# First raw-semaphore version of the whole macaron block: ternary FFN, softclamped causal attention, ternary FFN on five engines

A Trainium2 kernel in raw Bass, reviewed for correctness before it was run.

## The reference

~~~python
import numpy as np
import jax
import jax.numpy as jnp
def _softmax(x, axis=-1):
    return jax.nn.softmax(x, axis=axis)
def _gelu(x):
    return jax.nn.gelu(x, approximate=True)
def _silu(x):
    return jax.nn.silu(x)
def _sigmoid(x):
    return jax.nn.sigmoid(x)
def _layernorm(x, axis=-1, eps=1e-05):
    m = jnp.mean(x, axis=axis, keepdims=True)
    v = jnp.var(x, axis=axis, keepdims=True)
    return (x - m) / jnp.sqrt(v + eps)
def _scatter_add(tgt, idx, src, axis=0):
    return tgt.at[idx].add(src)
def _segment_sum(src, seg, n):
    return jax.ops.segment_sum(src, seg, n)
kernel_name = 'mk_macaron_d1_jaxref_r8_7b8f40'
def setup_inputs(seed: int=0):
    np.random.seed(seed)
    _w = jnp.asarray
    def _L0_attn_setup():
        import jax, jax.numpy as jnp
        import numpy as np
        B, N, D = (2, 256, 128)
        H, DH = (16, 64)
        SOFTCLAMP = 50.0
        SCALE = DH ** (-0.5)
        key = jax.random.key(seed)
        ks = jax.random.split(key, 5)
        std = D ** (-0.5)
        return {'x': jax.random.normal(ks[0], (B, N, D), dtype=jnp.float32), 'Wq': jax.random.normal(ks[1], (H * DH, D), dtype=jnp.float32) * std, 'Wk': jax.random.normal(ks[2], (H * DH, D), dtype=jnp.float32) * std, 'Wv': jax.random.normal(ks[3], (H * DH, D), dtype=jnp.float32) * std, 'Wo': jax.random.normal(ks[4], (D, H * DH), dtype=jnp.float32) * std}
    _L0_attn_in = _L0_attn_setup()
    def _L0_ffn_setup():
        import jax, jax.numpy as jnp
        import numpy as np
        EPS = 1e-08
        def _ternary_linear(x, w):
            alpha = jnp.mean(jnp.abs(w))
            w_t = jnp.sign(w) * (jnp.abs(w) > 0.5 * alpha).astype(w.dtype)
            w_q = w + jax.lax.stop_gradient(w_t - w)
            d = x.shape[-1]
            rms = jnp.sqrt(jnp.sum(x * x, axis=-1, keepdims=True)) / jnp.sqrt(jnp.asarray(d, x.dtype))
            x_norm = x / (rms + EPS)
            return jnp.einsum('bsd,fd->bsf', x_norm, w_q)
        key = jax.random.key(seed)
        k1, k2, k3 = jax.random.split(key, 3)
        d_model, d_ff = (128, 512)
        B, S = (4, 512)
        x = jax.random.normal(k1, (B, S, d_model), dtype=jnp.float32)
        w_up = jax.random.normal(k2, (d_ff, d_model), dtype=jnp.float32) * 0.02
        w_down = jax.random.normal(k3, (d_model, d_ff), dtype=jnp.float32) * 0.02
        return {'x': x, 'w_up': w_up, 'w_down': w_down}
    _L0_ffn_in = _L0_ffn_setup()
    _d = {'L0_attn_x': _L0_attn_in['x'], 'L0_attn_Wq': _L0_attn_in['Wq'], 'L0_attn_Wk': _L0_attn_in['Wk'], 'L0_attn_Wv': _L0_attn_in['Wv'], 'L0_attn_Wo': _L0_attn_in['Wo'], 'L0_ffn_w_up': _L0_ffn_in['w_up'], 'L0_ffn_w_down': _L0_ffn_in['w_down']}
    _x0 = _d['L0_attn_x']
    _d['L0_attn_x'] = jax.random.normal(jax.random.fold_in(jax.random.key(seed), 1), (1, 2048, 128), dtype=_x0.dtype)
    del _x0
    return _d
def reference(L0_attn_x, L0_attn_Wq, L0_attn_Wk, L0_attn_Wv, L0_attn_Wo, L0_ffn_w_up, L0_ffn_w_down):
    def _L0_attn_ref(x, Wq, Wk, Wv, Wo):
        import jax, jax.numpy as jnp
        import numpy as np
        B, N, D = (2, 256, 128)
        H, DH = (16, 64)
        SOFTCLAMP = 50.0
        SCALE = DH ** (-0.5)
        b, n, _ = x.shape
        q = jnp.einsum('bnd,fd->bnf', x, Wq).reshape(b, n, H, DH).transpose(0, 2, 1, 3)
        k = jnp.einsum('bnd,fd->bnf', x, Wk).reshape(b, n, H, DH).transpose(0, 2, 1, 3)
        v = jnp.einsum('bnd,fd->bnf', x, Wv).reshape(b, n, H, DH).transpose(0, 2, 1, 3)
        sim = jnp.einsum('bhid,bhjd->bhij', q, k) * SCALE
        sim = SOFTCLAMP * jnp.tanh(sim / SOFTCLAMP)
        causal = jnp.tril(jnp.ones((n, n), dtype=bool))
        sim = jnp.where(causal, sim, jnp.finfo(sim.dtype).min)
        attn = jax.nn.softmax(sim, axis=-1)
        out = jnp.einsum('bhij,bhjd->bhid', attn, v)
        out = out.transpose(0, 2, 1, 3).reshape(b, n, H * DH)
        return jnp.einsum('bnf,df->bnd', out, Wo)
    def _L0_ffn_ref(x, w_up, w_down):
        import jax, jax.numpy as jnp
        import numpy as np
        EPS = 1e-08
        def _ternary_linear(x, w):
            alpha = jnp.mean(jnp.abs(w))
            w_t = jnp.sign(w) * (jnp.abs(w) > 0.5 * alpha).astype(w.dtype)
            w_q = w + jax.lax.stop_gradient(w_t - w)
            d = x.shape[-1]
            rms = jnp.sqrt(jnp.sum(x * x, axis=-1, keepdims=True)) / jnp.sqrt(jnp.asarray(d, x.dtype))
            x_norm = x / (rms + EPS)
            return jnp.einsum('bsd,fd->bsf', x_norm, w_q)
        h = jax.nn.gelu(_ternary_linear(x, w_up), approximate=False)
        return _ternary_linear(h, w_down)
    x = L0_attn_x
    x = x + 0.5 * _L0_ffn_ref(_layernorm(x, axis=-1), L0_ffn_w_up, L0_ffn_w_down)
    x = x + _L0_attn_ref(_layernorm(x, axis=-1), L0_attn_Wq, L0_attn_Wk, L0_attn_Wv, L0_attn_Wo)
    x = x + 0.5 * _L0_ffn_ref(_layernorm(x, axis=-1), L0_ffn_w_up, L0_ffn_w_down)
    return x
_drawn_inputs = setup_inputs
def setup_inputs(seed=0):
    import zlib
    import numpy as np
    out = dict(_drawn_inputs(seed))
    spreads = {}
    factors = {}
    for name, (base, spread) in spreads.items():
        noise = np.random.default_rng([zlib.crc32(name.encode()), seed]).standard_normal(out[name].shape)
        drawn = base * np.exp(spread * noise) if base else spread * noise
        out[name] = jnp.asarray(drawn.astype(out[name].dtype))
    for name, factor in factors.items():
        out[name] = (out[name] * factor).astype(out[name].dtype)
    return out
~~~

## The kernel

A first version; none has passed the check yet.

The kernel runs the whole block with X resident in SBUF. It ternarises both FFN weights once, then runs FFN, 16-head attention two heads at a time, and FFN again. FFN activations and Q/K are split into high and low float32r parts so that fast matmuls keep fp32-like accuracy, with K2 holding the half-swapped copy of K1 for the cross terms. Attention is a rotated software pipeline over 40 causal units per head pair, with projection, denominator and output jobs slotted onto two side PSUM banks, and hand-counted semaphores order every engine.

~~~python
from contextlib import ExitStack
import concourse.bass as bass
from concourse import mybir
ALU = mybir.AluOpType
ACT = mybir.ActivationFunctionType
F32 = mybir.dt.float32
F32R = mybir.dt.float32r
P = 128
CH = 512
TPC = CH // P
LEAD = 2
ROT = 4
def causal_units(chunks):
    units = []
    for c in reversed(range(chunks)):
        units += [(c, TPC * c + k, P * k) for k in range(TPC)]
        units += [(c, jt, 0) for jt in reversed(range(TPC * c))]
    return units
def bass_macaron_block(nc: bass.Bass, x, wq, wk, wv, wo, w_up, w_down, out):
    _, N, D = x.shape
    F = w_up.shape[0]
    HDH = wq.shape[0]
    DH = 64
    PAIRS = HDH // P
    TILES = N // P
    CHUNKS = N // CH
    FT = F // P
    LN_EPS, RMS_EPS = 1e-5, 1e-8
    SOFTCLAMP = 50.0
    SCALE = DH ** -0.5
    assert D == P and N % CH == 0 and HDH % P == 0 and P == 2 * DH and F % P == 0 and CHUNKS == 4
    UNITS_OF = causal_units(CHUNKS)
    UNITS = len(UNITS_OF)
    first_unit = {c: min(u for u, x_ in enumerate(UNITS_OF) if x_[0] == c) for c in range(CHUNKS)}
    last_unit = {c: max(u for u, x_ in enumerate(UNITS_OF) if x_[0] == c) for c in range(CHUNKS)}
    rank = {c: CHUNKS - 1 - c for c in range(CHUNKS)}
    diag_rank = {}
    for u, (c, jt, _) in enumerate(UNITS_OF):
        if jt >= TPC * c:
            diag_rank[u] = len(diag_rank) + 1
    DIAGS = len(diag_rank)
    JOBS = [
        (4, "K", 0, 0), (6, "V", 0, 0), (8, "Q", 0, 0), (10, "WT", 0, 1), (12, "WoT", 0, 0),
        (14, "K", 3, 1), (16, "V", 3, 1), (17, "den", 3, 0), (18, "Q", 3, 1), (20, "out", 3, 0),
        (21, "K", 2, 1), (23, "V", 2, 1), (27, "Q", 2, 1), (29, "den", 2, 0), (31, "out", 2, 0),
        (32, "K", 1, 1), (33, "V", 1, 1), (35, "Q", 1, 1), (37, "den", 1, 0), (39, "out", 1, 0),
        (41, "den", 0, 0), (43, "out", 0, 0),
    ]
    FIRST_JOBS = [(0, "WT", 0, 0)] + [(0, j, c, 0) for c in (3, 2, 1) for j in "KVQ"]
    LAST_JOBS = [j for j in JOBS if not j[3]]
    CHAIN = {"K": 1, "Q": 1, "den": 3}
    NJ, NFJ = len(JOBS), len(FIRST_JOBS)
    NC = sum(CHAIN.get(j[1], 0) for j in JOBS)
    NFC = sum(CHAIN.get(j[1], 0) for j in FIRST_JOBS)
    assert NJ % 2 == 0 and NFJ % 2 == 0
    with ExitStack() as ctx:
        def sb(name, shape, dt=F32):
            return ctx.enter_context(nc.sbuf_tensor(name, shape, dt))
        def sem(name):
            return ctx.enter_context(nc.semaphore(name))
        psum = ctx.enter_context(nc.psum_tensor("psum", [P, 8, CH], F32))
        ident = sb("ident", [P, P])
        ones = sb("ones", [P, P])
        X = sb("X", [P, TILES, D])
        w_up_nat = sb("w_up_nat", [P, FT, D])
        w_dn_nat = sb("w_dn_nat", [P, F])
        tern_neg = sb("tern_neg", [P, F])
        w_up_t = sb("w_up_t", [P, F], F32R)
        w_dn_t = sb("w_dn_t", [P, FT, D], F32R)
        abs_sum = sb("abs_sum", [P, 2])
        thr = sb("thr", [P, 4])
        stats = sb("stats", [P, TILES, 6])
        mv = sb("mv", [P, TILES, 2])
        root_in = sb("root_in", [P, 2, TILES])
        root_out = sb("root_out", [P, 2, TILES])
        small = sb("small", [P, TILES])
        scale_t = sb("scale_t", [P, TILES])
        xn = sb("xn", [P, 2, TPC, D])
        xaT = sb("xaT", [P, N])
        yT = sb("yT", [P, N])
        Qs = sb("Qs", [P, 2, N], F32R)
        K1 = sb("K1", [P, 2, N], F32R)
        K2 = sb("K2", [P, 2, N], F32R)
        V = sb("V", [P, TILES, P])
        clamped = sb("clamped", [P, 2, 2, CH])
        probs = sb("probs", [P, 4, 2, CH])
        psums = sb("psums", [P, 2, 2, CH])
        den_t = sb("den_t", [P, CH])
        den_r = sb("den_r", [P, CH // 32])
        den_b = sb("den_b", [P, CH])
        rden = sb("rden", [P, CH])
        OT = sb("OT", [P, 2, CH])
        raw_qkv = sb("raw_qkv", [P, 3, D])
        raw_o = sb("raw_o", [P, P])
        WT = sb("WT", [P, 3, P])
        WoT = sb("WoT", [P, D])
        xh = K1[:, 0, 0:2 * CH].rearrange("p (b n) -> p b n", b=2)
        xl = K1[:, 1, 0:2 * CH].rearrange("p (b n) -> p b n", b=2)
        hh = Qs[:, 0, :].rearrange("p (f n) -> p f n", f=FT)
        hl = Qs[:, 1, :].rearrange("p (f n) -> p f n", f=FT)
        h = probs[:, :, :, :].rearrange("p a b n -> p (a b) n").rearrange("p (b f) n -> p b f n", b=2)
        hsq = [clamped[:, :, :, :].rearrange("p a b n -> p (a b) n"), psums[:, :, :, :].rearrange("p a b n -> p (a b) n")]
        consts_ready = sem("consts_ready")
        x_loaded = [sem(f"x_loaded{c}") for c in range(CHUNKS)]
        ffn_w_loaded = sem("ffn_w_loaded")
        vstep = sem("vstep")
        gstep = sem("gstep")
        abs_summed = sem("abs_summed")
        thr_summed = sem("thr_summed")
        tern_ready = sem("tern_ready")
        tern_turned = sem("tern_turned")
        tern_stored = sem("tern_stored")
        root_asked = sem("root_asked")
        root_done = sem("root_done")
        xn_ready = sem("xn_ready")
        xn_turned = sem("xn_turned")
        xh_ready = sem("xh_ready")
        xl_ready = sem("xl_ready")
        up_done = sem("up_done")
        gelu_done = sem("gelu_done")
        sq_done = sem("sq_done")
        h_split = sem("h_split")
        down_done = sem("down_done")
        ss_done = sem("ss_done")
        yT_stored = sem("yT_stored")
        y_turned = sem("y_turned")
        x_updated = sem("x_updated")
        yT_cleared = sem("yT_cleared")
        xaT_stored = sem("xaT_stored")
        raw_loaded = sem("raw_loaded")
        raw_o_loaded = sem("raw_o_loaded")
        side_done = sem("side_done")
        side_taken = sem("side_taken")
        vchain = sem("vchain")
        k_swapped = sem("k_swapped")
        scored = sem("scored")
        clamp_done = sem("clamp_done")
        exp_done = sem("exp_done")
        masked = sem("masked")
        summed = sem("summed")
        pv_done = sem("pv_done")
        normed = sem("normed")
        out_stored = sem("out_stored")
        x_v = x[0].rearrange("(t p) d -> p t d", p=P)
        out_v = out[0].rearrange("(t p) d -> p t d", p=P)
        wqkv_rows = [w.rearrange("(a p) d -> a p d", p=P) for w in (wq, wk, wv)]
        wo_cols = wo.rearrange("d (a f) -> a d f", f=P)
        def S(slot):
            return psum[:, 2 * slot:2 * slot + 2, :]
        def O(q):
            return psum[:, 4 + q % 2, :]
        def side(i):
            return psum[:, 6 + i % 2, :]
        Y_BANK, SS_BANK = psum[:, 6, :], psum[:, 7, :]
        block = ctx.enter_context(nc.Block())
        @block.sync
        def _(sp):
            for c in range(CHUNKS):
                sp.dma_start(X[:, TPC * c:TPC * (c + 1), :], x_v[:, TPC * c:TPC * (c + 1), :]).then_inc(x_loaded[c], 16)
                if c == 0:
                    sp.dma_start(w_up_nat[:, :, :], w_up.rearrange("(t p) d -> p t d", p=P)).then_inc(ffn_w_loaded, 16)
                    sp.dma_start(w_dn_nat[:, :], w_down).then_inc(ffn_w_loaded, 16)
            def load_qkv(pair):
                for i, w in enumerate(wqkv_rows):
                    sp.dma_start(raw_qkv[:, i, :], w[pair]).then_inc(raw_loaded, 16)
            def swap_k(pair, c, taken):
                sp.wait_ge(side_taken, taken)
                sp.wait_ge(k_swapped, (pair * CHUNKS + rank[c]) * 32)
                cols = slice(CH * c, CH * (c + 1))
                sp.dma_start(K2[DH:P, :, cols].bitcast(F32), K1[0:DH, :, cols].bitcast(F32)).then_inc(k_swapped, 16)
                sp.dma_start(K2[0:DH, :, cols].bitcast(F32), K1[DH:P, :, cols].bitcast(F32)).then_inc(k_swapped, 16)
            load_qkv(0)
            sp.dma_start(raw_o[:, :], wo_cols[0]).then_inc(raw_o_loaded, 16)
            for i, (_, kind, c, _) in enumerate(FIRST_JOBS):
                if kind == "K":
                    swap_k(0, c, i + 1)
            def pair_loads(p, jobs):
                base = p * NJ + NFJ
                for i, (_, kind, c, nxt) in enumerate(jobs):
                    if kind == "K":
                        swap_k(p + 1 if nxt else p, c, base + i + 1)
                        if not nxt and p is not PAIRS - 1:
                            load_qkv(p + 1)
                    if kind == "WoT" and p is not PAIRS - 1:
                        sp.wait_ge(side_taken, base + i + 1)
                        sp.dma_start(raw_o[:, :], wo_cols[p + 1]).then_inc(raw_o_loaded, 16)
            with sp.Fori(0, PAIRS - 1) as p:
                pair_loads(p, JOBS)
            pair_loads(PAIRS - 1, LAST_JOBS)
            for c in range(CHUNKS):
                sp.wait_ge(x_updated, 2 * CHUNKS + 1 + c)
                sp.dma_start(out_v[:, TPC * c:TPC * (c + 1), :], X[:, TPC * c:TPC * (c + 1), :]).then_inc(out_stored, 16)
            sp.wait_ge(out_stored, 16 * CHUNKS)
        @block.tensor
        def _(pe):
            pe.wait_ge(consts_ready, 3)
            pe.wait_ge(abs_summed, 2)
            pe.matmul(SS_BANK[:, 0:2], ones[:, :], abs_sum[:, :], start=True, stop=True).then_inc(thr_summed, 1)
            pe.wait_ge(tern_ready, 2)
            for f in range(FT):
                pe.transpose(psum[:, 0, P * f:P * (f + 1)], w_up_nat[:, f, :], ident[:, :])
            for f in range(FT):
                last = pe.transpose(psum[:, 1, P * f:P * (f + 1)], w_dn_nat[:, P * f:P * (f + 1)], ident[:, :])
            last.then_inc(tern_turned, 1)
            pe.wait_ge(tern_stored, 2)
            def turn_xn(n, free):
                pe.wait_ge(xn_ready, n + 1)
                if free is not None:
                    pe.wait_ge(*free)
                for t in range(TPC):
                    last = pe.transpose(psum[:, n % 2, P * t:P * (t + 1)], xn[:, n % 2, t, :], ident[:, :])
                last.then_inc(xn_turned, 1)
            def ffn(k):
                b = CHUNKS * k
                def turn(c):
                    n = 2 * b + c
                    turn_xn(n, (xl_ready, b + c - 1) if c >= 2 else None)
                turn(0)
                for c in range(CHUNKS):
                    if c + 1 < CHUNKS:
                        turn(c + 1)
                    pe.wait_ge(xl_ready, b + c + 1)
                    pe.wait_ge(xh_ready, b + c + 1)
                    for f in range(FT):
                        if c > 0:
                            pe.wait_ge(gelu_done, FT * (b + c - 1) + f + 1)
                        bank = psum[:, 2 + f, :]
                        w = w_up_t[:, P * f:P * (f + 1)]
                        pe.matmul(bank, w, xh[:, c % 2, :], start=True, stop=False)
                        pe.matmul(bank, w, xl[:, c % 2, :], start=False, stop=True).then_inc(up_done, 1)
                    if c > 0:
                        down(b, c - 1)
                down(b, CHUNKS - 1)
                for c in range(CHUNKS):
                    turn_y(k, 2 * CHUNKS * k + c, c)
            def down(b, c):
                if c > 0:
                    pe.wait_ge(yT_stored, b + c)
                for f in range(FT):
                    pe.wait_ge(h_split, FT * (b + c) + f + 1)
                    w = w_dn_t[:, f, :]
                    pe.matmul(Y_BANK, w, hh[:, f, :], start=(f == 0), stop=False)
                    last = pe.matmul(Y_BANK, w, hl[:, f, :], start=False, stop=(f == FT - 1))
                last.then_inc(down_done, 1)
                pe.wait_ge(gstep, 3 * (b + c + 1))
                for t in range(TPC):
                    i = TPC * c + t
                    last = pe.matmul(SS_BANK[:, i:i + 1], hsq[c % 2][:, 0, P * t:P * (t + 1)], ones[:, 0:1],
                                     start=True, stop=True)
                last.then_inc(ss_done, 1)
            def turn_y(k, n, c):
                if k is not None:
                    pe.wait_ge(yT_stored, CHUNKS * k + c + 1)
                if c >= 2:
                    pe.wait_ge(x_updated, n - 1)
                for t in range(TPC):
                    last = pe.transpose(psum[:, c % 2, P * t:P * (t + 1)],
                                        yT[:, CH * c + P * t:CH * c + P * (t + 1)], ident[:, :])
                last.then_inc(y_turned, 1)
            ffn(0)
            for c in range(CHUNKS):
                turn_xn(CHUNKS + c, (xaT_stored, c - 1) if c >= 2 else None)
            pe.wait_ge(xaT_stored, CHUNKS)
            def job(i_in, base, entry, pair, first=False):
                _, kind, c, _ = entry
                bank = side(i_in)
                cols = slice(CH * c, CH * (c + 1))
                if not first:
                    pe.wait_ge(side_taken, base + i_in - 1)
                elif i_in > 0:
                    pe.wait_ge(side_taken, max(i_in - 1, 1))
                if kind in "KQ":
                    last = pe.matmul(bank, WT[:, "QKV".index(kind), :], xaT[:, cols], start=True, stop=True)
                elif kind == "V":
                    for t in range(TPC):
                        a = CH * c + P * t
                        last = pe.matmul(bank[:, P * t:P * (t + 1)], xaT[:, a:a + P], WT[:, 2, :],
                                         start=True, stop=True)
                elif kind == "WT":
                    pe.wait_ge(raw_loaded, (pair + 1) * 48)
                    for i in range(3):
                        last = pe.transpose(bank[:, P * i:P * (i + 1)], raw_qkv[:, i, :], ident[:, :])
                elif kind == "WoT":
                    pe.wait_ge(raw_o_loaded, (pair + 1) * 16)
                    last = pe.transpose(bank[:, 0:P], raw_o[:, :], ident[:, :])
                elif kind == "den":
                    pe.wait_ge(summed, pair * UNITS + last_unit[c] + 1)
                    for a in range(2):
                        last = pe.matmul(bank[DH * a:DH * (a + 1), :], ones[:, 0:DH], psums[:, rank[c] % 2, a, :],
                                         start=True, stop=True)
                elif kind == "out":
                    pe.wait_ge(normed, pair * CHUNKS + rank[c] + 1)
                    last = pe.matmul(bank, WoT[:, :], OT[:, rank[c] % 2, :], start=True, stop=True)
                last.then_inc(side_done, 1)
            def first_use(jt, c):
                return jt % TPC == (0 if jt >= TPC * c else TPC - 1)
            def score(pair, u, need=None, fresh=False):
                c, jt, off = UNITS_OF[u]
                slot = u % 2
                if not (fresh and u < 2):
                    pe.wait_ge(clamp_done, pair * UNITS + u - 1)
                if need is not None:
                    pe.wait_ge(side_taken, need)
                if c == CHUNKS - 1 and first_use(jt, c):
                    pe.wait_ge(k_swapped, (pair * CHUNKS + rank[jt // TPC] + 1) * 32)
                for a in range(2):
                    o = S(slot)[:, a, off:CH]
                    q = Qs[:, a, CH * c + off:CH * (c + 1)]
                    pe.matmul(o, K1[:, a, P * jt:P * (jt + 1)], q, start=True, stop=False)
                    last = pe.matmul(o, K2[:, a, P * jt:P * (jt + 1)], q, start=False, stop=True)
                last.then_inc(scored, 1)
            def attend(pair, u, need=None, fresh=False):
                c, jt, off = UNITS_OF[u]
                first, last_one = u == first_unit[c], u == last_unit[c]
                if u in diag_rank:
                    pe.wait_ge(masked, pair * DIAGS + diag_rank[u])
                else:
                    pe.wait_ge(exp_done, pair * UNITS + u + 1)
                if first and not fresh:
                    pe.wait_ge(normed, pair * CHUNKS + rank[c] - 1)
                if need is not None:
                    pe.wait_ge(side_taken, need)
                for a in range(2):
                    o = O(rank[c])[DH * a:DH * (a + 1), off:CH]
                    last = pe.matmul(o, V[:, jt, DH * a:DH * (a + 1)], probs[:, u % 4, a, off:CH],
                                     start=first, stop=last_one)
                last.then_inc(pv_done, 1)
            def slot(pair, s, jobs, base, fresh=False, last=False):
                def after(kind, c, nxt):
                    return base + 1 + next(i for i, e in enumerate(jobs) if e[1:] == (kind, c, nxt))
                u = s + LEAD
                if u < UNITS:
                    need = after("K", 0, 0) if u == UNITS_OF.index((3, TPC - 1, 0)) else after("Q", 0, 0) if u == first_unit[0] else None
                    score(pair, u, need, fresh)
                elif not last:
                    need = after("Q", 3, 1) if u == UNITS else after("K", 2, 1) if u == UNITS + TPC else None
                    score(pair + 1, u - UNITS, need)
                for i, e in enumerate(jobs):
                    if e[0] == s:
                        job(i, base, e, pair + 1 if e[3] else pair)
                if s < UNITS:
                    attend(pair, s, after("V", 0, 0) if s == UNITS_OF.index((3, TPC - 1, 0)) else None, fresh)
                else:
                    attend(pair + 1, s - UNITS, after("V", 3, 1) if s == UNITS else None)
            for i, e in enumerate(FIRST_JOBS):
                job(i, 0, e, 0, first=True)
            pe.wait_ge(side_taken, NFJ)
            for u in range(LEAD):
                score(0, u, fresh=True)
            for s in range(ROT):
                slot(0, s, [], 0, fresh=True)
            with pe.Fori(0, PAIRS - 1) as p:
                for s in range(ROT, ROT + UNITS):
                    slot(p, s, JOBS, p * NJ + NFJ)
            for s in range(ROT, UNITS):
                slot(PAIRS - 1, s, LAST_JOBS, (PAIRS - 1) * NJ + NFJ, last=True)
            for i, e in enumerate(LAST_JOBS):
                if e[0] >= UNITS:
                    job(i, (PAIRS - 1) * NJ + NFJ, e, PAIRS - 1)
            pe.wait_ge(side_taken, (PAIRS - 1) * NJ + NFJ + len(LAST_JOBS))
            for c in range(CHUNKS):
                turn_y(None, CHUNKS + c, c)
            ffn(1)
        @block.scalar
        def _(act):
            def roots(n):
                act.wait_ge(root_asked, n + 1)
                act.activation(root_out[:, :, :], root_in[:, :, :], ACT.Sqrt).then_inc(root_done, 1)
            def high_part(b, c):
                act.wait_ge(xn_turned, 2 * b + c + 1)
                if c >= 2:
                    act.wait_ge(up_done, FT * (b + c - 1))
                act.copy(xh[:, c % 2, :], psum[:, c % 2, :]).then_inc(xh_ready, 1)
            def ffn(k):
                b = CHUNKS * k
                high_part(b, 0)
                for c in range(CHUNKS):
                    if c + 1 < CHUNKS:
                        high_part(b, c + 1)
                    for f in range(FT):
                        act.wait_ge(up_done, FT * (b + c) + f + 1)
                        if c >= 2:
                            act.wait_ge(h_split, FT * (b + c - 2) + f + 1)
                            act.wait_ge(sq_done, FT * (b + c - 2) + f + 1)
                        act.activation(h[:, c % 2, f, :], psum[:, 2 + f, :], ACT.Gelu).then_inc(gelu_done, 1)
                    if c > 0:
                        store_y(b, c - 1)
                    for f in range(FT):
                        act.wait_ge(gelu_done, FT * (b + c) + f + 1)
                        if c >= 2 and f == 0:
                            act.wait_ge(ss_done, b + c - 1)
                        o = hsq[c % 2][:, f, :]
                        act.activation(o, h[:, c % 2, f, :], ACT.Square).then_inc(sq_done, 1)
                store_y(b, CHUNKS - 1)
            def store_y(b, c):
                act.wait_ge(down_done, b + c + 1)
                act.copy(yT[:, CH * c:CH * (c + 1)], Y_BANK).then_inc(yT_stored, 1)
            roots(0)
            ffn(0)
            roots(1)
            roots(2)
            for c in range(CHUNKS):
                act.wait_ge(xn_turned, CHUNKS + c + 1)
                act.copy(xaT[:, CH * c:CH * (c + 1)], psum[:, c % 2, :]).then_inc(xaT_stored, 1)
            def clamp(pair, u, fresh=False):
                c, jt, off = UNITS_OF[u]
                act.wait_ge(scored, pair * UNITS + u + 1)
                if not (fresh and u < 2):
                    act.wait_ge(exp_done, pair * UNITS + u - 1)
                act.activation(clamped[:, u % 2, :, off:CH], S(u % 2)[:, :, off:CH], ACT.Tanh,
                               scale=SCALE / SOFTCLAMP).then_inc(clamp_done, 1)
            def exps(pair, u, fresh=False):
                c, jt, off = UNITS_OF[u]
                act.wait_ge(clamp_done, pair * UNITS + u + 1)
                if not (fresh and u < 4):
                    act.wait_ge(pv_done, pair * UNITS + u - 3)
                    act.wait_ge(summed, pair * UNITS + u - 3)
                act.activation(probs[:, u % 4, :, off:CH], clamped[:, u % 2, :, off:CH], ACT.Exp,
                               scale=SOFTCLAMP).then_inc(exp_done, 1)
            def slot(pair, s, fresh=False, last=False):
                if s + 1 < UNITS:
                    clamp(pair, s + 1, fresh)
                elif not last:
                    clamp(pair + 1, s + 1 - UNITS)
                exps(pair + s // UNITS, s % UNITS, fresh)
            clamp(0, 0, True)
            for s in range(ROT):
                slot(0, s, True)
            with act.Fori(0, PAIRS - 1) as p:
                for s in range(ROT, ROT + UNITS):
                    slot(p, s)
            for s in range(ROT, UNITS):
                slot(PAIRS - 1, s, last=True)
            roots(3)
            ffn(1)
            roots(4)
        @block.gpsimd
        def _(pool):
            pool.memset(ones[:, :], 1.0).then_inc(consts_ready, 1)
            pool.memset(ident[:, :], 0.0).then_inc(consts_ready, 1)
            pool.wait_ge(consts_ready, 2)
            pool.affine_select(out=ident[:, :], in_=ident[:, :], pattern=[[-1, P]], compare_op=ALU.not_equal,
                               fill=1.0, base=0, channel_multiplier=1).then_inc(consts_ready, 1)
            def sum_squares(k):
                for c in range(CHUNKS):
                    n = CHUNKS * k + c
                    sq = hsq[c % 2]
                    pool.wait_ge(sq_done, FT * (n + 1))
                    pool.tensor_tensor(sq[:, 0, :], sq[:, 0, :], sq[:, 1, :], ALU.add).then_inc(gstep, 1)
                    pool.tensor_tensor(sq[:, 2, :], sq[:, 2, :], sq[:, 3, :], ALU.add).then_inc(gstep, 1)
                    pool.wait_ge(gstep, 3 * n + 2)
                    pool.tensor_tensor(sq[:, 0, :], sq[:, 0, :], sq[:, 2, :], ALU.add).then_inc(gstep, 1)
            def mask(pair, u):
                c, jt, off = UNITS_OF[u]
                pool.wait_ge(exp_done, pair * UNITS + u + 1)
                pool.wait_ge(consts_ready, 3)
                tile = probs[:, u % 4, :, off:off + P]
                pool.affine_select(out=tile, in_=tile, pattern=[[0, 2], [1, P]], compare_op=ALU.is_ge,
                                   fill=0.0, base=0, channel_multiplier=-1).then_inc(masked, 1)
            sum_squares(0)
            for s in range(ROT):
                mask(0, s)
            with pool.Fori(0, PAIRS - 1) as p:
                for s in range(ROT, ROT + UNITS):
                    if s % UNITS in diag_rank:
                        mask(p + s // UNITS, s % UNITS)
            for s in range(ROT, UNITS):
                if s in diag_rank:
                    mask(PAIRS - 1, s)
            sum_squares(1)
        @block.vector
        def _(dve):
            steps = [0]
            def step(ins):
                steps[0] += 1
                ins.then_inc(vstep, 1)
                dve.wait_ge(vstep, steps[0])
            dve.wait_ge(ffn_w_loaded, 32)
            w_up_flat = w_up_nat[:, :, :].rearrange("p t d -> p (t d)")
            for i, w in enumerate((w_up_flat, w_dn_nat[:, :])):
                dve.scalar_tensor_tensor(tern_neg[:, :], w, -1.0, w, ALU.mult, ALU.max).then_inc(abs_summed, 1)
                dve.wait_ge(abs_summed, 2 * i + 1)
                dve.tensor_reduce(abs_sum[:, i:i + 1], tern_neg[:, :], mybir.AxisListType.X,
                                  ALU.add).then_inc(abs_summed, 1)
                dve.wait_ge(abs_summed, 2 * i + 2)
            dve.wait_ge(thr_summed, 1)
            dve.tensor_scalar(thr[:, 0:2], SS_BANK[:, 0:2], 0.5 / (F * D), None, ALU.mult)
            step(dve.tensor_scalar(thr[:, 2:4], SS_BANK[:, 0:2], -0.5 / (F * D), None, ALU.mult))
            for i, w in enumerate((w_up_flat, w_dn_nat[:, :])):
                step(dve.tensor_scalar(tern_neg[:, :], w, thr[:, 2 + i:3 + i], None, ALU.is_lt))
                dve.scalar_tensor_tensor(w, w, thr[:, i:i + 1], tern_neg[:, :], ALU.is_gt,
                                         ALU.subtract).then_inc(tern_ready, 1)
                dve.wait_ge(tern_ready, i + 1)
            dve.wait_ge(tern_turned, 1)
            dve.tensor_copy(w_up_t[:, :], psum[:, 0, :]).then_inc(tern_stored, 1)
            dve.tensor_copy(w_dn_t[:, :, :].rearrange("p t d -> p (t d)"), psum[:, 1, :]).then_inc(tern_stored, 1)
            dve.memset(yT[:, :], 0.0).then_inc(yT_cleared, 1)
            def statistics(c):
                for t in range(TPC * c, TPC * (c + 1)):
                    ins = dve.bn_stats(stats[:, t, :], X[:, t, :])
                step(ins)
                for t in range(TPC * c, TPC * (c + 1)):
                    ins = dve.bn_aggr(mv[:, t, :], stats[:, t, :])
                step(ins)
            def norm_scale(n, with_rms):
                step(dve.tensor_scalar(root_in[:, 0, :], mv[:, :, 1], LN_EPS, None, ALU.add))
                if with_rms:
                    step(dve.reciprocal(small[:, :], root_in[:, 0, :]))
                    ins = dve.tensor_tensor(root_in[:, 1, :], small[:, :], mv[:, :, 1], ALU.mult)
                else:
                    ins = dve.tensor_copy(root_in[:, 1, :], root_in[:, 0, :])
                ins.then_inc(root_asked, 1)
                dve.wait_ge(root_done, n + 1)
                if with_rms:
                    step(dve.scalar_tensor_tensor(small[:, :], root_out[:, 1, :], RMS_EPS, root_out[:, 0, :],
                                                  ALU.add, ALU.mult))
                    step(dve.reciprocal(scale_t[:, :], small[:, :]))
                else:
                    step(dve.reciprocal(scale_t[:, :], root_out[:, 0, :]))
            def normalise(n, c):
                if n >= 2:
                    dve.wait_ge(xn_turned, n - 1)
                for t in range(TPC):
                    i = TPC * c + t
                    ins = dve.tensor_scalar(xn[:, n % 2, t, :], X[:, i, :], mv[:, i, 0:1], scale_t[:, i:i + 1],
                                            ALU.subtract, ALU.mult)
                ins.then_inc(xn_ready, 1)
            def low_part(b, c):
                dve.wait_ge(xh_ready, b + c + 1)
                if c >= 2:
                    dve.wait_ge(up_done, FT * (b + c - 1))
                dve.tensor_tensor(xl[:, c % 2, :], psum[:, c % 2, :], xh[:, c % 2, :].bitcast(F32),
                                  ALU.subtract).then_inc(xl_ready, 1)
            def ffn(k, n_root):
                b = CHUNKS * k
                n = 2 * b
                normalise(n, 0)
                normalise(n + 1, 1)
                low_part(b, 0)
                for c in range(CHUNKS):
                    if c + 1 < CHUNKS:
                        low_part(b, c + 1)
                    if c + 2 < CHUNKS:
                        normalise(n + c + 2, c + 2)
                    if c > 0:
                        dve.wait_ge(down_done, b + c)
                    for f in range(FT):
                        dve.wait_ge(gelu_done, FT * (b + c) + f + 1)
                        step(dve.tensor_copy(hh[:, f, :], h[:, c % 2, f, :]))
                        dve.tensor_tensor(hl[:, f, :], h[:, c % 2, f, :], hh[:, f, :].bitcast(F32),
                                          ALU.subtract).then_inc(h_split, 1)
                dve.wait_ge(ss_done, b + CHUNKS)
                dve.tensor_scalar(root_in[:, 0, :], SS_BANK[:, 0:TILES], 1.0 / F, None,
                                  ALU.mult).then_inc(root_asked, 1)
                dve.wait_ge(root_done, n_root + 1)
                step(dve.tensor_scalar(small[:, :], root_out[:, 0, :], RMS_EPS, 2.0, ALU.add, ALU.mult))
                step(dve.reciprocal(scale_t[:, :], small[:, :]))
                for c in range(CHUNKS):
                    dve.wait_ge(y_turned, n + c + 1)
                    for t in range(TPC):
                        i = TPC * c + t
                        ins = dve.scalar_tensor_tensor(X[:, i, :], psum[:, c % 2, P * t:P * (t + 1)],
                                                       scale_t[:, i:i + 1], X[:, i, :], ALU.mult, ALU.add)
                    ins.then_inc(x_updated, 1)
            for c in range(CHUNKS):
                dve.wait_ge(x_loaded[c], 16)
                statistics(c)
            norm_scale(0, True)
            ffn(0, 1)
            dve.wait_ge(x_updated, CHUNKS)
            for c in range(CHUNKS):
                statistics(c)
            norm_scale(2, False)
            for c in range(CHUNKS):
                normalise(CHUNKS + c, c)
            dve.memset(yT[:, :], 0.0).then_inc(yT_cleared, 1)
            def split(bank, c, T, chain):
                cols = slice(CH * c, CH * (c + 1))
                lo, hi = slice(0, DH), slice(DH, P)
                dve.tensor_copy(T[lo, 0, cols], bank[lo, :])
                dve.tensor_copy(T[hi, 1, cols], bank[hi, :]).then_inc(vchain, 1)
                dve.wait_ge(vchain, chain + 1)
                dve.tensor_tensor(T[hi, 0, cols], bank[lo, :], T[lo, 0, cols].bitcast(F32), ALU.subtract)
                return dve.tensor_tensor(T[lo, 1, cols], bank[hi, :], T[hi, 1, cols].bitcast(F32), ALU.subtract)
            def take(i, base, entry, pair, chain, first=False):
                _, kind, c, _ = entry
                bank = side(i)
                cols = slice(CH * c, CH * (c + 1))
                dve.wait_ge(side_done, base + i + 1)
                if kind == "K":
                    if not first:
                        dve.wait_ge(scored, (pair - 1) * UNITS + first_unit[c] + TPC)
                    split(bank, c, K1, chain).then_inc(side_taken, 1)
                elif kind == "Q":
                    if not first:
                        dve.wait_ge(scored, (pair - 1) * UNITS + last_unit[c] + 1)
                    split(bank, c, Qs, chain).then_inc(side_taken, 1)
                elif kind == "V":
                    if not first:
                        dve.wait_ge(pv_done, (pair - 1) * UNITS + first_unit[c] + TPC)
                    dve.tensor_copy(V[:, TPC * c:TPC * (c + 1), :].rearrange("p t f -> p (t f)"),
                                    bank).then_inc(side_taken, 1)
                elif kind == "WT":
                    dve.tensor_copy(WT[:, :, :].rearrange("p i f -> p (i f)"), bank[:, 0:3 * P]).then_inc(side_taken, 1)
                elif kind == "WoT":
                    dve.tensor_copy(WoT[:, :], bank[:, 0:P]).then_inc(side_taken, 1)
                elif kind == "den":
                    dve.transpose(den_t[:, :], bank).then_inc(side_taken, 1)
                    dve.wait_ge(side_taken, base + i + 1)
                    own = den_t[:, :].rearrange("p (b k) -> p b k", k=32)
                    dve.reciprocal(den_r[:, :], own[:, :, 0]).then_inc(vchain, 1)
                    dve.wait_ge(vchain, chain + 1)
                    dve.tensor_copy(den_b[:, :].rearrange("p (b k) -> p b k", k=32),
                                    den_r[:, :].unsqueeze(2).broadcast_to([P, CH // 32, 32])).then_inc(vchain, 1)
                    dve.wait_ge(vchain, chain + 2)
                    dve.transpose(rden[:, :], den_b[:, :]).then_inc(vchain, 1)
                    dve.wait_ge(vchain, chain + 3)
                    dve.wait_ge(pv_done, pair * UNITS + last_unit[c] + 1)
                    dve.tensor_tensor(OT[:, rank[c] % 2, :], O(rank[c]), rden[:, :], ALU.mult).then_inc(normed, 1)
                elif kind == "out":
                    dve.tensor_tensor(yT[:, cols], bank, yT[:, cols], ALU.add).then_inc(side_taken, 1)
            def add_probs(pair, u):
                c, jt, off = UNITS_OF[u]
                if u in diag_rank:
                    dve.wait_ge(masked, pair * DIAGS + diag_rank[u])
                else:
                    dve.wait_ge(exp_done, pair * UNITS + u + 1)
                dve.wait_ge(summed, pair * UNITS + u)
                total = psums[:, rank[c] % 2, :, off:CH]
                new = probs[:, u % 4, :, off:CH]
                if u == first_unit[c]:
                    dve.tensor_copy(total, new).then_inc(summed, 1)
                else:
                    dve.tensor_tensor(total, total, new, ALU.add).then_inc(summed, 1)
            def chain_before(jobs, i):
                return sum(CHAIN.get(e[1], 0) for e in jobs[:i])
            def slot(pair, s, jobs, base, chain):
                for i, e in enumerate(jobs):
                    if e[0] == s:
                        take(i, base, e, pair + 1 if e[3] else pair, chain + chain_before(jobs, i))
                if s < UNITS:
                    add_probs(pair, s)
                elif s < UNITS + ROT and jobs is not LAST_JOBS:
                    add_probs(pair + 1, s - UNITS)
            for i, e in enumerate(FIRST_JOBS):
                take(i, 0, e, 0, chain_before(FIRST_JOBS, i), first=True)
            for s in range(ROT):
                slot(0, s, [], 0, 0)
            with dve.Fori(0, PAIRS - 1) as p:
                for s in range(ROT, ROT + UNITS):
                    slot(p, s, JOBS, p * NJ + NFJ, p * NC + NFC)
            for s in range(ROT, UNITS + ROT):
                slot(PAIRS - 1, s, LAST_JOBS, (PAIRS - 1) * NJ + NFJ, (PAIRS - 1) * NC + NFC)
            for c in range(CHUNKS):
                dve.wait_ge(y_turned, CHUNKS + c + 1)
                dve.tensor_tensor(X[:, TPC * c:TPC * (c + 1), :].rearrange("p t d -> p (t d)"), psum[:, c % 2, :],
                                  X[:, TPC * c:TPC * (c + 1), :].rearrange("p t d -> p (t d)"),
                                  ALU.add).then_inc(x_updated, 1)
                dve.wait_ge(x_updated, CHUNKS + c + 1)
                statistics(c)
            norm_scale(3, True)
            ffn(1, 4)
_INS = ["L0_attn_x", "L0_attn_Wq", "L0_attn_Wk", "L0_attn_Wv", "L0_attn_Wo", "L0_ffn_w_up", "L0_ffn_w_down"]
def kernel(**inputs):
    import numpy as _np
    import concourse.bacc as _bacc
    from concourse import mybir as _mybir
    from concourse.bass_utils import run_bass_kernel_spmd as _run
    nc = _bacc.Bacc("TRN2", target_bir_lowering=False, num_devices=1)
    arrays, args = {}, []
    for name in _INS:
        a = _np.ascontiguousarray(inputs[name])
        arrays[f"in_{name}_dram"] = a
        args.append(nc.dram_tensor(f"in_{name}_dram", a.shape, _mybir.dt.from_np(a.dtype), kind="ExternalInput").ap())
    shape = tuple(inputs["L0_attn_x"].shape)
    args.append(nc.dram_tensor("out_0_dram", shape, _mybir.dt.float32, kind="ExternalOutput").ap())
    bass_macaron_block(nc, *args)
    r = _run(nc, [arrays], core_ids=[0])
    return r.results[0]["out_0_dram"]
~~~

## The check

The check is the build for the chip, then a run in the instruction-level simulator with its race detector on. The run must end, and the outputs must be finite and agree with the reference within bounds. The ways it can end:

A. it passes
B. a data race: two accesses to the same memory (SBUF, PSUM or DRAM) that nothing orders, a PSUM bank conflict among them
C. a semaphore race: a wait that different increments can meet, or an increment or clear that is not ordered with a wait and can change what the wait sees
D. deadlock or hang: instructions wait on each other for ever, whether the build finds the cycle, the simulator stops, or the run times out
E. NaN or inf turns up in an output or on the way
F. wrong values: finite, but they differ from the reference by more than the check allows
G. a read of memory that was never written or still holds another tile's data, or an access out of bounds
H. the build refuses the kernel: no space, an operand or instruction that the hardware rules do not allow, or a check of the builder such as low-precision accumulation
I. the chip stops the program with an error

## The review, before the run

**Weight threshold, the least trusted place.** The vector loop over `(w_up_flat, w_dn_nat)` increments `abs_summed` twice per weight: once on `scalar_tensor_tensor` and once on `tensor_reduce`. The values are:
- 1: |w_up| written
- 2: `abs_sum[:, 0:1]` written
- 3: |w_down| written
- 4: `abs_sum[:, 1:2]` written

The vector engine's own waits, `2 * i + 1` and `2 * i + 2`, match this. The tensor engine uses `pe.wait_ge(abs_summed, 2)` and then reads both columns with `pe.matmul(SS_BANK[:, 0:2], ones[:, :], abs_sum[:, :], ...)`. At 2 only column 0 exists.

The other wait, `consts_ready` at 3, concerns only gpsimd constants and is met while the weights are still loading. Nothing else orders the matmul after the second reduce. The Trainium skill ("Trainium Architecture — The Big Picture") says engines run in parallel and synchronise only through semaphores.

The timing makes it certain. After value 2 the vector engine still has two 512-element fp32 passes to run, while the idle PE issues a two-column matmul at once. The PE reads column 1 before it is written, and the later `tensor_reduce` write is unordered with that read.

The stale column is NaN. A NaN threshold makes both `is_lt` and `is_gt` false, so w_down would become all zeros: finite and wrong. The unordered pair should be reported when the second reduce writes, before the vector engine consumes the sum. A NaN check on the matmul itself would fire sooner. The wait needs to be 4.

**FFN.** These hold:
- `xn` slots wait `xn_turned >= n - 1`; banks 0/1 wait `xl_ready`, which itself follows `xh_ready`.
- Up banks 2–5 wait for the previous chunk's `gelu_done`.
- `hh`/`hl` are rewritten only after `down_done >= b + c`.
- `hsq` waits `ss_done >= b + c - 1`; gpsimd makes three `gstep` increments per chunk and PE waits `3 * (b + c + 1)`.
- `Y_BANK` waits `yT_stored`; root requests 0–4 line up on both engines.

**Attention counts.** UNITS = 40, DIAGS = 16, NJ = 22, NFJ = 10, and 12 last jobs. `side_taken` ends at 10 + 154 + 12 = 176, which is PE's final wait. All bases are even, so side-bank parity holds. `vchain` adds 6 first and then 20 per trip, matching NFC and NC.

**Reuse across pairs.**
- K chunk c is last used at its diagonal units, so `first_unit[c] + TPC` is right for `scored` (K) and `pv_done` (V). Q waits `last_unit[c] + 1`.
- `swap_k` serialises the pairs of 16-increments on `k_swapped`, and PE waits full multiples of 32 at the first use of each key chunk.
- Score slots, `clamped` and `probs` wait for units u-2, u-2 and u-4. Probs wait for both `pv_done` and `summed`.
- O banks wait `normed` at `4p + rank - 1`; `psums` is reused two ranks later, after its `den` job.
- `raw_qkv` and `raw_o` reload only after their transposes are taken.

No wait cycle appears: PE, scalar and vector slots each need only earlier work from the others.

**Layouts and numerics.** K1·Q gives hh+ll and K2·Q gives the cross terms. The mask keeps i ≥ j. Two 32×32 block transposes broadcast the reciprocal correctly. Exponents stay below e^50. RMS scaling commutes with the down projection, and the factor 0.5 comes from `(root + eps) * 2` inverted. The first attend unit has off = 0, so `start` covers the whole bank in both partition halves.

**Build.** SBUF use is about 150 KiB per partition. The only doubtful operand is K2: DMA writes it through a float32 bitcast and matmul reads it as float32r.

Chances: A 2%, B 56%, C 3%, D 3%, E 17%, F 3%, G 8%, H 7%, I 1%.

Forecast: B

## The result

The version read memory that it had not written, or went out of bounds.

~~~text
RuntimeError: Attempt to read data for sbuf tensor abs_sum (id: 14) accessed memory that's partially uninitialized
~~~

## The repair

A later version passed the same check. Against the failing version:

~~~diff
--- before.py
+++ after.py
@@ -61,6 +61,7 @@
         psum = ctx.enter_context(nc.psum_tensor("psum", [P, 8, CH], F32))
         ident = sb("ident", [P, P])
         ones = sb("ones", [P, P])
+        causal = sb("causal", [P, 2, P])
         X = sb("X", [P, TILES, D])
         w_up_nat = sb("w_up_nat", [P, FT, D])
         w_dn_nat = sb("w_dn_nat", [P, F])
@@ -194,7 +195,7 @@
         @block.tensor
         def _(pe):
             pe.wait_ge(consts_ready, 3)
-            pe.wait_ge(abs_summed, 2)
+            pe.wait_ge(abs_summed, 4)
             pe.matmul(SS_BANK[:, 0:2], ones[:, :], abs_sum[:, :], start=True, stop=True).then_inc(thr_summed, 1)
             pe.wait_ge(tern_ready, 2)
             for f in range(FT):
@@ -441,6 +442,11 @@
             pool.wait_ge(consts_ready, 2)
             pool.affine_select(out=ident[:, :], in_=ident[:, :], pattern=[[-1, P]], compare_op=ALU.not_equal,
                                fill=1.0, base=0, channel_multiplier=1).then_inc(consts_ready, 1)
+            pool.memset(causal[:, :, :], 1.0).then_inc(consts_ready, 1)
+            pool.wait_ge(consts_ready, 4)
+            pool.affine_select(out=causal[:, :, :], in_=causal[:, :, :], pattern=[[0, 2], [1, P]],
+                               compare_op=ALU.is_ge, fill=0.0, base=0, channel_multiplier=-1).then_inc(consts_ready, 1)
+            pool.wait_ge(consts_ready, 5)
             def sum_squares(k):
                 for c in range(CHUNKS):
                     n = CHUNKS * k + c
@@ -453,10 +459,8 @@
             def mask(pair, u):
                 c, jt, off = UNITS_OF[u]
                 pool.wait_ge(exp_done, pair * UNITS + u + 1)
-                pool.wait_ge(consts_ready, 3)
                 tile = probs[:, u % 4, :, off:off + P]
-                pool.affine_select(out=tile, in_=tile, pattern=[[0, 2], [1, P]], compare_op=ALU.is_ge,
-                                   fill=0.0, base=0, channel_multiplier=-1).then_inc(masked, 1)
+                pool.tensor_tensor(tile, tile, causal[:, :, :], ALU.mult).then_inc(masked, 1)
             sum_squares(0)
             for s in range(ROT):
                 mask(0, s)
~~~

## Which parts matter

Each of these was run through the same check:

- only the part of the repair at lines 64 to 64 (from `X = sb("X", [P, TILES, D])`) of the failing version: read memory that it had not written, or went out of bounds, as before
- only the part of the repair at lines 197 to 197 (from `pe.wait_ge(abs_summed, 2)`) of the failing version: passed the check

## Why

The fault is the count in `pe.wait_ge(abs_summed, 2)`, which guards a matmul that needs the value 4.

The vector engine's loop over `(w_up_flat, w_dn_nat[:, :])` increments `abs_summed` twice per trip. The first increment is on `scalar_tensor_tensor`, which forms the absolute values. The second is on `tensor_reduce`, which writes `abs_sum[:, i:i + 1]`. Counted out, the values mean:

- 1, trip i = 0: |w_up| is in `tern_neg`.
- 2, trip i = 0: column 0 of `abs_sum` is written.
- 3, trip i = 1: |w_down| is in `tern_neg`.
- 4, trip i = 1: column 1 of `abs_sum` is written.

The vector engine waits on each value in turn (`2 * i + 1`, `2 * i + 2`), so 4 can be reached only after both reduces have completed.

The tensor engine waits for `consts_ready` at 3, which comes from the constants built on gpsimd and says nothing about the weights. It then waits for `abs_summed` at 2 and issues `pe.matmul(SS_BANK[:, 0:2], ones[:, :], abs_sum[:, :], start=True, stop=True)`. That operand is both columns.

At value 2 the vector engine has still to run the second absolute-value pass, wait for 3, and run the second reduce. In the failing run the matmul read `abs_sum` inside that interval.

Column 0 held data and column 1 had never been written. This fits the message's words that the tensor `abs_sum` "accessed memory that's partially uninitialized". The message names no instruction, but this matmul is the only reader of `abs_sum` in the kernel.

The line of the repair that matters is `pe.wait_ge(abs_summed, 4)`. Applied alone, it passed the check. It is a cure rather than a way to quiet the checker: 4 is the completion of the second reduce, and the vector engine's own waits keep any earlier increment from standing in for it. The same wait also orders the second reduce's write before the matmul's read.

The rest of the repair has nothing to do with this failure. It adds a `causal` tile, builds it once on gpsimd, and replaces the per-unit `affine_select` in `mask` with a multiply. It also drops the `consts_ready` wait inside `mask`, since gpsimd now waits for 5 before any mask runs. The `causal` allocation alone failed as before. The other mask lines were not run alone, but the run with only the changed wait passed with the original mask in place, so they are not needed for the check.

The evidence does not settle whether the race detector would also have reported the same pair of accesses, since the run stopped at the uninitialised read. No time for either engine is shown, so the interval is known from the code and from the outcome only.

## On a chip

Yes, the fault can do harm on a chip. The Trainium skill, in "Trainium Architecture — The Big Picture", says engines run in parallel and synchronise only through semaphores, so with the wait at 2 the matmul may read whatever bytes column 1 holds, and the code then ternarises `w_dn_nat` against a threshold made from them. No chip run is shown, and what those bytes would be is not known.

## The review in hindsight

The review named the cause, the line and the cure ("The wait needs to be 4") and then chose the wrong letter. It gave B 56% and G 8%.

The step that went wrong is: "The unordered pair should be reported when the second reduce writes". That assumed that the race report, and not a refusal of the earlier read, would be the first thing to stop the run. The review had itself placed the matmul's read before the reduce's write, and even noted that a check on the matmul "would fire sooner", but it called that a NaN check.

It also called the column "stale". The code shows that the only writer of `abs_sum` is the `tensor_reduce` in that loop, so before the second reduce column 1 holds nothing that the kernel wrote. A read of never-written bytes can be refused at the read itself, while the race as the review described it needs the later write as well. That ordering pointed to G before any run.

## What to carry to other kernels

When one semaphore is incremented several times per loop trip, list what each value means and compare every waiter on another engine with the last value that its operands need, not with the number of trips. Here two trips gave four increments, and a consumer of both trips' results waited for 2. When a missing order lets a read overtake the first write of a buffer, the read of unwritten memory can stop the run before any race on the later write is reported.
